# A change to a kernel

A Trainium2 kernel in raw Bass. Each change is traced through the code before it is run; then its result is given, and at the end why.

## The inputs

The reference program's inputs, by name, type and shape:

~~~text
L0_attn_x: float32 [1, 2048, 128]
L0_attn_W1: float32 [256, 128]
L0_attn_b1: float32 [256]
L0_attn_W2: float32 [128, 256]
L0_attn_b2: float32 [128]
L0_attn_Wq: float32 [128, 128]
L0_attn_Wk: float32 [128, 128]
L0_attn_Wv: float32 [128, 128]
L0_attn_Wo: float32 [128, 128]
L0_ffn_w_gate: int32 [384, 128]
L0_ffn_w_up: int32 [384, 128]
L0_ffn_w_down: int32 [128, 384]
L0_c: float32 [1, 128]
L0_wmod: float32 [128, 768]
~~~

## The kernel

This version passes the check below. Parts that the changes do not touch are left out, as marked.

~~~python
from contextlib import ExitStack
import numpy as np
import concourse.bass as bass
from concourse import mybir
F32, BF16, I32 = mybir.dt.float32, mybir.dt.bfloat16, mybir.dt.int32
ALU = mybir.AluOpType
ACT = mybir.ActivationFunctionType
AX = mybir.AxisListType
T, D, H = 2048, 128, 16
DH = D // H
P = 128
NT = T // P
BT = 512
NB = T // BT
TPB = BT // P
GH = 4
NG = H // GH
VW = 2 * DH
PARTS = 3
SHIFT_ROW = 96
HID = 384
NM = HID // P
MH = 2 * D // P
STEPS = NG * NT
EPS, LN_EPS = 1e-6, 1e-5
FFN_SCALE = 1.0 / 127.0
HEADROOM = 48.0
ARENA = 41 * 256
# ... lines 29 to 35 stand in the diff
    def __init__(self, eng, sem, start=0):
        self.eng, self.sem, self.start, self.n = eng, sem, start, 0
    def did(self, ins):
        ins.then_inc(self.sem, 1)
        self.n += 1
    def after(self):
        self.eng.wait_ge(self.sem, self.start + self.n)
def build(nc, x, columns, wmod, fixed, w1t, w2t, w_att, wgt, wut, wdt, out):
    with ExitStack() as ctx:
        def sb(name, shape, dt=F32):
            return ctx.enter_context(nc.sbuf_tensor(name, shape, dt))
        def sem(name):
            return ctx.enter_context(nc.semaphore(name))
        q_scr = nc.dram_tensor("q_scr", (PARTS, D, T), BF16, kind="Internal").ap()
        k_scr = nc.dram_tensor("k_scr", (H, PARTS, DH, T), BF16, kind="Internal").ap()
        shift_scr = nc.dram_tensor("shift_scr", (H, PARTS, T), BF16, kind="Internal").ap()
        w1_sb = sb("w1_sb", [P, MH * P])
        w2_sb = sb("w2_sb", [P, MH, D])
        w_att_sb = sb("w_att_sb", [P, 4, D])
        wk_sb, wv_sb, wq_sb, wo_sb = (w_att_sb[:, i, :] for i in range(4))
        wmod_sb = sb("wmod_sb", [P, 6 * D])
        mod = sb("mod", [P, 6 * D])
        fixed_sb = sb("fixed_sb", [P, P + H])
        ident_sb = fixed_sb[:, 0:P]
        hs_sb = fixed_sb[:, P:P + H]
        ones_bf = sb("ones_bf", [P, T], BF16)
# ... lines 62 to 67 stand in the diff
        mhalf = sb("mhalf", [P, NT])
        wg_f, wu_f = sb("wg_f", [P, HID]), sb("wu_f", [P, HID])
        wd_f = sb("wd_f", [P, NM, D])
        x_tm = sb("x_tm", [P, NT, D])
        K_op = sb("K_op", [P, H, T], BF16)
        Q_op = sb("Q_op", [P, 2 * H * BT], BF16)
        V_op = sb("V_op", [P, NT, H * VW + VW])
        probs = sb("probs", [P, 4, 2 * BT])
        O_sb = sb("O_sb", [P, NG, BT])
        arena = sb("arena", [P, ARENA])
        at = [0]
        def tmp(words, *shape, dt=F32):
            v = arena[:, at[0]:at[0] + words]
            at[0] += words
            assert at[0] <= ARENA
            if dt != F32:
                v = v.bitcast(dt)
            if len(shape) == 2:
                v = v.rearrange("p (a b) -> p a b", a=shape[0])
            return v
        num_T = tmp(BT)
        den_T = tmp(BT)
        over = at[0]
        h_tm = tmp(NT * D, NT, D)
        sp_tm = tmp(NT * D, NT, D)
# ... lines 93 to 110 stand in the diff
        at[0] = over
        rec_T = tmp(BT)
        att_T = tmp(BT)
        junk = tmp(BT)
        x1 = tmp(BT, TPB, D)
        sp1 = tmp(BT, TPB, D)
        sq1 = tmp(BT, TPB, D)
        h2 = tmp(BT, TPB, D)
        h2_T = tmp(BT)
        th = [tmp(BT) for _ in range(NM)]
        gl = [tmp(BT) for _ in range(NM)]
        hid = tmp(NM * BT, NM, BT)
        y = tmp(BT, TPB, D)
        stat = sb("stat", [P, NT, 6])
        mv = sb("mv", [P, NT, 2])
        small = sb("small", [P, 16, NT])
        (rstd, n2, a2, y0, yc, t1, t2, rt, u, ln_u, nmr, dv0, inn, dn, fac, spare) = \
            (small[:, i, :] for i in range(16))
        kmax = sb("kmax", [P, 8])
        ok = sb("ok", [P, 3, NB])
        flag_f = sb("flag_f", [P, 4])
        flag_i = sb("flag_i", [P, 2], I32)
        mx = sb("mx", [P, TPB, H])
        ps = ctx.enter_context(nc.psum_tensor("ps", [P, 8, 512], F32))
        def bank(i):
            return ps[:, i, :]
# ... lines 137 to 143 stand in the diff
        k_stored q_stored v_done kmax_ready bound shift_ready shift_stored K_filled Q_filled Q_loaded ones_ready
        scores exped pv_done o_evac norm wo_ps h2_done h2T_ps h2T_done gate_ps up_ps gate_th
# ... lines 146 to 152 stand in the diff
        o_in = [sem(f"o_in{g}") for g in range(NG)]
        K_loaded = [sem(f"K_loaded{g}") for g in range(NG)]
        def q_slot(s):
            return lambda h: Q_op[:, bass.ds(s * (H * BT) + h * BT, BT)]
        block = ctx.enter_context(nc.Block())
        QUERY_LOADS = PARTS * PARTS + 1
        @block.sync
        def _(sp):
            xt = x.rearrange("(t p) d -> p t d", p=P)
            for b in range(NB):
                sp.dma_start(x_tm[:, TPB * b:TPB * (b + 1), :], xt[:, TPB * b:TPB * (b + 1), :]).then_inc(x_in[b], 16)
            for dst, src in ((fixed_sb[:, :], fixed), (w1_sb[:, :], w1t), (w2_sb[:, :, :], w2t),
                             (w_att_sb[:, :, :], w_att)):
                sp.dma_start(dst, src).then_inc(S["w_in"], 16)
            for dst, src in ((wg_i, wgt), (wu_i, wut), (wd_i, wdt)):
                sp.dma_start(dst, src).then_inc(S["ffn_in"], 16)
# ... lines 169 to 176 stand in the diff
                    sp.dma_start(K_op[PARTS * DH * a:PARTS * DH * (a + 1), GH * g:GH * (g + 1), :], src)\
                        .then_inc(K_loaded[g], 16)
            def load_q(slot, b, loaded):
                q3 = Q_op[:, slot * H * BT:(slot + 1) * H * BT].rearrange("p (h t) -> p h t", h=H)
                tb = slice(b * BT, (b + 1) * BT)
# ... lines 182 to 210 stand in the diff
            def gather(Bk, g):
                sp.wait_ge(S["o_evac"], NG * Bk + g + 1)
                if Bk % NB and g == 0:
                    sp.wait_ge(S["norm"], Bk)
                for j in range(GH):
                    rows = slice(GH * DH * g + DH * j, GH * DH * g + DH * (j + 1))
                    sp.dma_start(num_T[rows, :], O_sb[32 * j:32 * j + DH, g, :]).then_inc(o_in[g], 16)
                    sp.dma_start(den_T[rows, :], O_sb[32 * j + DH:32 * j + 2 * DH, g, :]).then_inc(o_in[g], 16)
            ot = out.rearrange("(t p) d -> p t d", p=P)
            def store(Bk):
                b = Bk % NB
                sp.wait_ge(S["y_ready"], Bk + 1)
                sp.dma_start(ot[:, TPB * b:TPB * (b + 1), :], y).then_inc(S["y_stored"], 16)
            def blocks(p):
                for b in range(NB):
# ... lines 226 to 228 left out
                    if b + 1 < NB:
                        if not p:
                            sp.wait_ge(q_st[b + 1], 16)
                            sp.wait_ge(shift_st[b + 1], 16)
                            sp.wait_ge(S["Q_filled"], 2)
                        sp.wait_ge(S["Q_loaded"], 16 * QUERY_LOADS * (Bk + 1))
# ... lines 235 to 241 stand in the diff
                            store(Bk - 1)
                gather(NB * (p + 1) - 1, NG - 1)
                store(NB * (p + 1) - 1)
                sp.wait_ge(S["y_stored"], 16 * NB * (p + 1))
            blocks(0)
            sp.wait_ge(S["flag_ready"], 1)
            with sp.If(sp.value_load(flag_i[0:1, 0:1], min_val=0, max_val=1)):
                sp.wait_ge(S["max_zero"], 1)
                for b in range(NB):
                    sp.wait_ge(S["max_taken"], NT * GH * b + 1)
# ... lines 252 to 261 stand in the diff
            pool.memset(half[:, :], 0.5).then_inc(S["const_ready"], 1)
            pool.memset(mhalf[:, :], -0.5).then_inc(S["const_ready"], 1)
            pool.memset(V_op[:, :, :], 1.0).then_inc(S["ones_ready"], 1)
            pool.wait_ge(S["const_ready"], 2)
# ... lines 266 to 269 left out
            def fill_k(g):
                hg = slice(GH * g, GH * (g + 1))
                pool.memset(K_op[64:96, hg, :].bitcast(F32), 0.0).then_inc(S["K_filled"], 1)
                pool.wait_ge(S["K_filled"], 2 * g + 1)
                pool.memset(K_op[96:128, hg, :].bitcast(F32), ONE_PAIR).then_inc(S["K_filled"], 1)
                pool.wait_ge(S["K_filled"], 2 * g + 2)
            pool.wait_ge(S["ones_ready"], 1)
# ... lines 277 to 282 stand in the diff
                pool.wait_ge(S["q_lo"], b + 1)
                pool.dma_start(q_scr[:, :, b * BT:(b + 1) * BT].rearrange("a f t -> f a t"), q_parts[b % 2])\
                    .then_inc(q_st[b], 16)
            pool.wait_ge(S["m2_ps"], NB)
            pool.memset(Q_op[64:128, H * BT:2 * H * BT].bitcast(F32), 0.0).then_inc(S["Q_filled"], 1)
# ... lines 288 to 294 stand in the diff
                root(small[:, 3, r4], small[:, 4, r4], mhalf[:, r4], 2 * Bk + 2, "epow_in", "epow_out")
            with pool.Fori(0, NB) as b:
                tail_roots(b)
            pool.wait_ge(S["flag_ready"], 1)
            with pool.If(pool.value_load(flag_i[0:1, 0:1], min_val=0, max_val=1)):
                pool.memset(Q_op[96:128, 0:H * BT].bitcast(F32), 0.0).then_inc(S["max_zero"], 1)
# ... lines 301 to 303 left out
        def _(act):
            act.dma_start(cols[:, 0:6], columns).then_inc(S["c_in"], 16)
            act.dma_start(wmod_sb[:, :], wmod).then_inc(S["wmod_in"], 16)
            act.wait_ge(S["c_in"], 16)
            act.activation(silu_c[:, 0:1], c_c, ACT.Exp, scale=-1.0).then_inc(S["silu_ready"], 1)
            def copy_hT(b):
                act.wait_ge(S["hT_ps"], b + 1)
                act.activation(hT[:, b, :], bank(b % 2), ACT.Identity, bias=mmu_c).then_inc(S["hT_sb"], 1)
            def tanh1(b):
                for m in range(MH):
# ... lines 314 to 323 stand in the diff
            root(rt, spare, 1)
            act.wait_ge(S["stat_ready"], 1)
# ... lines 326 to 336 stand in the diff
            root(dn, inn, 4)
            act.wait_ge(S["ln_in"], 1)
            act.activation(ln_u, u, ACT.Ln).then_inc(S["ln_out"], 1)
# ... lines 340 to 385 stand in the diff
            def block_steps(Bk, tails):
                for j in range(STEPS):
                    for half_ in range(2):
                        u = 2 * j + half_
                        act.wait_ge(S["scores"], Bk * 2 * STEPS + u + 1)
                        act.activation(probs[:, 2 * (j % 2) + half_, :], slot_bank(u % 3), ACT.Exp)\
# ... lines 392 to 397 left out
            def copy_h2(Bk):
                act.wait_ge(S["h2T_ps"], Bk + 1)
                act.activation(h2_T, M_bank, ACT.Identity).then_inc(S["h2T_done"], 1)
            def gate(Bk, m, from_bank):
                act.wait_ge(S["gate_ps"], Bk * NM + m + 1)
                act.activation(th[m], from_bank, ACT.Tanh, scale=0.5).then_inc(S["gate_th"], 1)
            def blocks(p):
# ... lines 405 to 409 left out
                for m in range(NM):
                    gate(last, m, bank(m))
# ... lines 412 to 416 left out
        def _(pe):
            pe.wait_ge(S["mod_ready"], 1)
            pe.wait_ge(S["wmod_in"], 16)
            for i in range(2):
                ins = pe.matmul(bank(6 + i)[:, 0:3 * D], silu_b[:, :], wmod_sb[:, 3 * D * i:3 * D * (i + 1)],
                                start=True, stop=True)
            ins.then_inc(S["pe_mod"], 1)
            pe.wait_ge(S["w_in"], 16 * 4)
            def transposes(src, b, done):
                for t in range(TPB):
                    ins = pe.transpose(bank(b % 2)[:, P * t:P * (t + 1)], src[:, TPB * b + t, :], ident_sb)
                ins.then_inc(S[done], 1)
            def metric_T(b):
                pe.wait_ge(S["h_ready"], b + 1)
                if b >= 2:
                    pe.wait_ge(S["hT_sb"], b - 1)
                transposes(h_tm, b, "hT_ps")
# ... lines 434 to 456 stand in the diff
                if b >= 2:
                    pe.wait_ge(S["vT_sb"], b - 1)
                transposes(sp_tm, b, "vT_ps")
            def k_of(b):
# ... lines 461 to 474 stand in the diff
                ins.then_inc(S["v_ps"], 1)
            def nk(b):
# ... lines 477 to 517 stand in the diff
                g, kt = divmod(j, NT)
                if kt == 0 and start:
                    pe.wait_ge(K_loaded[g], 16 * PARTS)
                queries = q_slot(Bk % 2)
                for half_ in range(2):
# ... lines 523 to 527 left out
                    for i in range(2):
                        h = GH * g + 2 * half_ + i
                        ins = pe.matmul(slot_bank(u % 3)[:, i, :], K_op[:, h, P * kt:P * (kt + 1)], queries(h),
                                        start=True, stop=True)
                    ins.then_inc(S["scores"], 1)
            def product(Bk, j):
# ... lines 534 to 537 left out
                for i in range(GH):
                    h = GH * g + i
                    ins = pe.matmul(O_bank[32 * i:32 * (i + 1), :], V_op[:, kt, VW * h:VW * h + 32],
                                    probs[:, 2 * (j % 2) + i // 2, BT * (i % 2):BT * (i % 2 + 1)],
                                    start=kt == 0, stop=kt == NT - 1, tile_position=(0, 32 * i))
                if kt == NT - 1:
                    ins.then_inc(S["pv_done"], 1)
            def t_wo(Bk):
                pe.wait_ge(S["norm"], Bk + 1)
                for t in range(TPB):
                    ins = pe.matmul(M_bank[:, P * t:P * (t + 1)], att_T[:, P * t:P * (t + 1)], wo_sb,
                                    start=True, stop=True)
                ins.then_inc(S["wo_ps"], 1)
            def t_transpose(Bk):
                pe.wait_ge(S["h2_done"], Bk + 1)
                for t in range(TPB):
                    ins = pe.transpose(M_bank[:, P * t:P * (t + 1)], h2[:, t, :], ident_sb)
                ins.then_inc(S["h2T_ps"], 1)
# ... lines 556 to 564 left out
            def t_down(Bk, to):
                pe.wait_ge(S["glu_done"], Bk * NM + NM)
                for t in range(TPB):
                    for m in range(NM):
                        ins = pe.matmul(to[:, P * t:P * (t + 1)], hid[:, m, P * t:P * (t + 1)], wd_f[:, m, :],
                                        start=m == 0, stop=m == NM - 1)
                ins.then_inc(S["down_ps"], 1)
# ... lines 572 to 587 left out
                        if j == AT_DOWN:
                            t_down(Bk - 1, M_bank)
            def blocks(p):
# ... lines 591 to 596 stand in the diff
                product(last, STEPS - 1)
                t_wo(last)
                t_transpose(last)
                for m in range(NM):
                    t_gate(last, m, bank(m))
                    t_up(last, m, bank(3 + m))
                if p == 0:
                    pe.wait_ge(S["flag_in"], 1)
                    pe.matmul(M_bank[0:1, 0:1], flag_f[:, 0:1], flag_f[:, 1:2], start=True, stop=True)\
                        .then_inc(S["flag_ps"], 1)
# ... lines 607 to 613 stand in the diff
                q_all = q_slot(0)
                with pe.Fori(0, NB) as b:
                    pe.wait_ge(S["max_loaded"], 16 * PARTS * PARTS * (b + 1))
                    for h in range(H):
                        for t in range(TPB):
                            pe.wait_ge(S["max_taken"], b * (H * TPB) + h * TPB + t + 1)
                            for i in range(NB):
                                ins = pe.matmul(bank(i), q_all(h)[:, P * t:P * (t + 1)],
                                                K_op[:, h, BT * i:BT * (i + 1)], start=True, stop=True)
                            ins.then_inc(S["max_scores"], 1)
                    pe.wait_ge(S["max_taken"], (b + 1) * (H * TPB) + 1)
                    for t in range(TPB):
                        ins = pe.transpose(M_bank[0:H, P * t:P * (t + 1)], mx[:, t, :], ident_sb)
                    ins.then_inc(S["max_T"], 1)
                blocks(1)
        @block.vector
        def _(dve):
# ... lines 631 to 633 left out
            def split_shift(c, sf, parts):
                c.after()
                c.did(dve.tensor_copy(parts[:, 0, :], sf))
                c.after()
                c.did(dve.tensor_tensor(sf, sf, parts[:, 0, :], ALU.subtract))
                c.after()
                c.did(dve.tensor_copy(parts[:, 1, :], sf))
                c.after()
                dve.tensor_tensor(parts[:, 2, :], sf, parts[:, 1, :], ALU.subtract).then_inc(S["shift_ready"], 1)
            def newton(dst, rough, a, tmp_):
                vec.did(dve.reciprocal(tmp_, rough))
                vec.after()
                vec.did(dve.scalar_tensor_tensor(tmp_, a, 0.5, tmp_, ALU.mult, ALU.mult))
# ... lines 647 to 652 left out
            for b in range(NB):
# ... lines 654 to 656 left out
                if b == 1:
                    dve.wait_ge(S["silu_ready"], 1)
# ... lines 659 to 662 left out
                    dve.tensor_scalar(silu_b[:, :], ones_bf[:, 0:P], silu_c[:, 0:1], c_c, ALU.mult, ALU.mult)\
                        .then_inc(S["mod_ready"], 1)
# ... lines 665 to 668 left out
            dve.tensor_scalar(spare, mv[:, :, 1], LN_EPS, None, ALU.add).then_inc(S["root_in"], 1)
            dve.wait_ge(S["pe_mod"], 1)
# ... lines 671 to 679 left out
            dve.scalar_tensor_tensor(nmr, mv[:, :, 0], -1.0, rstd, ALU.mult, ALU.mult).then_inc(S["stat_ready"], 1)
# ... lines 681 to 690 left out
            for b in range(NB):
# ... lines 692 to 695 left out
                dve.tensor_tensor(hb, hb, row3(0, TPB), ALU.add).then_inc(S["h_ready"], 1)
# ... lines 697 to 704 left out
            dve.tensor_scalar(a2, n2, 1.0, EPS, ALU.add, ALU.add).then_inc(S["root_in"], 1)
# ... lines 706 to 711 left out
            dve.scalar_tensor_tensor(t2, yc, 1.0, t1, ALU.add, ALU.mult).then_inc(S["root_in"], 1)
            vec.did(dve.tensor_tensor(dv0, y0, yc, ALU.subtract))
            vec.after()
            dve.wait_ge(S["root_in"], 3)
            vec.did(dve.tensor_tensor(t1, dv0, dv0, ALU.mult))
            vec.after()
            vec.did(dve.tensor_tensor(t1, n2, t1, ALU.subtract))
# ... lines 719 to 723 left out
            dve.tensor_tensor(u, yc, rt, ALU.add).then_inc(S["ln_in"], 1)
            dve.wait_ge(S["root_out"], 4)
            newton(dn, dn, inn, t1)
            vec.did(dve.tensor_scalar(t1, dn, EPS, None, ALU.add))
# ... lines 728 to 731 left out
            vec.did(dve.scalar_tensor_tensor(fac, ln_u, 0.001, fac, ALU.max, ALU.mult))
            vec.after()
            vec.did(dve.tensor_tensor(sp_tm[:, :, 0], dv0, fac, ALU.mult))
            for b in range(NB):
                for t in range(TPB * b, TPB * (b + 1)):
                    ins = dve.tensor_scalar(sp_tm[:, t, 1:D], sp_tm[:, t, 1:D], fac[:, t:t + 1], None, ALU.mult)
                    if t % TPB < TPB - 1:
                        vec.did(ins)
                ins.then_inc(S["v_ready"], 1)
            def metric(b):
                dve.wait_ge(S["m2_sb"], b + 1)
                vec.did(dve.tensor_scalar(g_fm[:, b, :], g_fm[:, b, :], 0.1, eta_c, ALU.mult, ALU.add))
                vec.after()
                vec.did(dve.scalar_tensor_tensor(g_fm[:, b, :], g_fm[:, b, :], -1.0, g_fm[:, b, :],
                                                 ALU.mult, ALU.max))
# ... lines 747 to 818 stand in the diff
                    dve.wait_ge(o_in[g], 16 * 2 * GH * Bk)
                dve.tensor_copy(O_sb[:, g, :], O_bank).then_inc(S["o_evac"], 1)
            TAIL_STEPS = 29
            class Tail:
# ... lines 823 to 825 left out
                def normalise(self):
# ... lines 827 to 829 left out
                    c.did(dve.reciprocal(rec_T, den_T))
                    c.did(dve.tensor_scalar(junk, den_T, SUM_FLOOR, None, ALU.is_ge, ALU.min, accum_out=ok[:, 1, 0:1]))
                    c.after()
                    dve.tensor_tensor(att_T, num_T, rec_T, ALU.mult).then_inc(S["norm"], 1)
                    c.did(dve.tensor_scalar(junk, num_T, BIG, None, ALU.is_le, ALU.min, accum_out=ok[:, 1, 1:2]))
                    c.after()
                    c.did(dve.tensor_scalar(junk, num_T, -BIG, None, ALU.is_ge, ALU.min, accum_out=ok[:, 1, 2:3]))
                    c.after()
                    c.did(dve.tensor_tensor(ok[:, 0, 0:3], ok[:, 0, 0:3], ok[:, 1, 0:3], ALU.min))
                def residual(self):
# ... lines 840 to 844 left out
                    c.did(dve.tensor_scalar(flat, M_bank, 0.1, 8.0, ALU.mult, ALU.min))
# ... lines 846 to 848 left out
                    for t in range(TPB):
                        c.did(dve.tensor_tensor_reduce(sq1[:, t, 1:D], sp1[:, t, 1:D], sp1[:, t, 1:D], 1.0, 0.0,
                                                       ALU.mult, ALU.add, var[:, t:t + 1]))
                    c.after()
                    dve.tensor_scalar(arg, var, 1.0, EPS, ALU.add, ALU.add).then_inc(S["epow_in"], 1)
# ... lines 854 to 867 left out
                    dve.tensor_scalar(var, mv[:, r4, 1], LN_EPS, None, ALU.add).then_inc(S["epow_in"], 1)
# ... lines 869 to 875 left out
                    dve.tensor_tensor(h2, h2, row3(3, TPB), ALU.add).then_inc(S["h2_done"], 1)
                def gated(self, m, gates):
                    n = self.Bk * NM + m
                    dve.wait_ge(S["gate_th"], n + 1)
                    dve.scalar_tensor_tensor(gl[m], th[m], 1.0, gates, ALU.add, ALU.mult).then_inc(S["gated"], 1)
                def glu(self, m, ups):
# ... lines 882 to 884 left out
                    dve.tensor_tensor(hid[:, m, :], ups, gl[m], ALU.mult).then_inc(S["glu_done"], 1)
                def result(self, downs):
# ... lines 887 to 892 left out
                    dve.tensor_tensor(y, y, x1, ALU.add).then_inc(S["y_ready"], 1)
                    assert c.n == TAIL_STEPS, c.n
            def blocks(p):
                for g in range(NG - 1):
                    evacuate(NB * p, g)
                if p == 0:
                    for b in range(NB):
                        dve.wait_ge(q_st[b], 16)
                        dve.wait_ge(shift_st[b], 16)
# ... lines 902 to 917 left out
                if p == 0:
                    tail.c.after()
                    dve.tensor_reduce(flag_f[:, 0:1], ok[:, 0, 0:3], AX.X, ALU.min).then_inc(S["flag_in"], 1)
                tail.residual()
                for m in range(NM):
                    tail.gated(m, bank(m))
                    tail.glu(m, bank(3 + m))
# ... lines 925 to 928 left out
                tail.result(bank(6))
# ... lines 930 to 932 left out
            with dve.If(dve.value_load(flag_i[0:1, 0:1], min_val=0, max_val=1)):
                MAX_STEPS = 4
                with dve.Fori(0, NB) as b:
                    for h in range(H):
                        for t in range(TPB):
                            dve.wait_ge(S["max_scores"], b * (H * TPB) + h * TPB + t + 1)
                            dve.tensor_reduce(mx[:, t, h:h + 1], ps[:, 0:NB, :], AX.XY, ALU.max)\
                                .then_inc(S["max_taken"], 1)
# ... lines 941 to 947 stand in the diff
_NAMES = ["x", "columns", "wmod", "fixed", "w1t", "w2t", "w_att", "wgt", "wut", "wdt"]
def kernel(**inputs):
    import concourse.bacc as _bacc
# ... lines 951 to 956 left out
    heads = np.repeat(np.eye(H, dtype=np.float32), DH, axis=0)
    lay = {
        "x": a["L0_attn_x"][0],
        "columns": np.concatenate([a["L0_attn_b1"].reshape(MH, P).T, a["L0_attn_b2"].reshape(D, 1), eta, -mu,
# ... lines 961 to 964 left out
        "w2t": a["L0_attn_W2"].T.reshape(MH, P, D).transpose(1, 0, 2),
# ... lines 966 to 979 left out
~~~

## The check

Each version is built for the chip and then run in the instruction-level simulator with its race detector on. The run must end, and the outputs must be finite and agree with the reference within bounds. A version can fail by a data race, a semaphore race, a deadlock, NaN or inf, wrong values, a read of memory that it has not written, or a refusal by the build. The simulator fills memory that was never written with NaN and refuses most reads of bytes that still belong to an earlier tile.

## Change 1, to the kernel above

~~~diff
--- before.py
+++ after.py
@@ -29,7 +29,7 @@
 SUM_FLOOR = 2.0 ** -86
 BIG = 1.0e38
 AT_WO, AT_TR, AT_GATE, AT_UP, AT_DOWN = 7, 14, (18, 22, 27), (20, 25, 30), 37
-NQ_BANK = (7, 0, 1, 4)
+M1_BANK, M2_BANK, NQ_BANK = ((2, 3), (4, 5), (6, 7), (7, 6)), (6, 7, 6, 7), (2, 3, 4, 5)
 AT_Q = (4, 12, 20)
 ONE_PAIR = float(np.array([0x3F803F80], np.uint32).view(np.float32)[0])
 class Chain:
@@ -62,6 +62,7 @@
         cols = sb("cols", [P, 8])
         b1_c, b2_c, eta_c, mmu_c, c_c, eta_s = cols[:, 0:2], cols[:, 2:3], cols[:, 3:4], cols[:, 4:5], cols[:, 5:6], \
             cols[:, 6:7]
+        hs_bf = sb("hs_bf", [P, H], BF16)
         silu_c = sb("silu_c", [P, 2])
         silu_b = sb("silu_b", [P, P])
         half = sb("half", [P, NT])
@@ -93,18 +94,20 @@
         g_fm = tmp(NB * BT, NB, BT)
         q_parts = [tmp(PARTS * BT // 2, PARTS, BT, dt=BF16) for _ in range(2)]
         shift_f = [O_sb[0:H, b, :] for b in range(NB)]
-        shift_parts = [tmp(PARTS * BT // 2, PARTS, BT, dt=BF16)[0:H, :, :] for _ in range(2)]
+        shift_bf = tmp(NB * BT // 2, NB, BT, dt=BF16)[0:H, :, :]
+        shift_parts = shift_bf[:, 0:PARTS, :]
         vT = h_tm.rearrange("p (b a) d -> p b (a d)", b=NB)
         spare_sp = sp_tm.rearrange("p (b a) d -> p b (a d)", b=NB)
-        qf, rq = spare_sp[:, 0, :], spare_sp[:, 1, :]
-        sqqs = [num_T, den_T]
+        qfs = [spare_sp[:, 0, :], spare_sp[:, 1, :]]
+        rqs = [spare_sp[:, 2, :], spare_sp[:, 3, :]]
+        sqqs = [v[:, BT // 2 * i:BT // 2 * (i + 1)].bitcast(BF16) for v in (num_T, den_T) for i in range(2)]
         second = Q_op[:, H * BT:2 * H * BT].bitcast(F32)
         hT = second[:, 0:NB * BT].rearrange("p (a b) -> p a b", a=NB)
         m1s = second[:, NB * BT:NB * BT + 2 * MH * BT].rearrange("p (a m b) -> p a m b", a=2, m=MH)
         k_parts = [probs[:, i, 0:PARTS * BT // 2].bitcast(BF16).rearrange("p (a b) -> p a b", a=PARTS)
-                   for i in range(2)]
+                   for i in range(2)] + [tmp(PARTS * BT // 2, PARTS, BT, dt=BF16)]
         rks = [probs[:, 2, 0:BT], probs[:, 2, BT:2 * BT]]
-        sqks = [probs[:, 3, 0:BT], probs[:, 3, BT:2 * BT]]
+        sqks = [probs[:, 3, BT // 2 * b:BT // 2 * (b + 1)].bitcast(BF16) for b in range(NB)]
         junk2 = probs[:, 3, BT:2 * BT]
         wg_i, wu_i = wg_f[:, :].bitcast(I32), wu_f[:, :].bitcast(I32)
         wd_i = wd_f[:, :, :].rearrange("p a b -> p (a b)").bitcast(I32)
@@ -137,7 +140,7 @@
         def slot_bank(s):
             return ps[:, 2 * s:2 * s + 2, :]
         O_bank, M_bank = bank(6), bank(7)
-        names = """c_in wmod_in w_in ffn_in const_ready pe_mod mod_ready silu_ready ffn_ready
+        names = """c_in wmod_in w_in hs_ready ffn_in const_ready pe_mod mod_ready silu_ready ffn_ready
         vec root_in root_out stat_ready xn_done ln_in ln_out h_ready v_ready
         hT_ps hT_sb m1_ps m1_sb m2_ps m2_sb vT_ps vT_sb k_ps q_ps v_ps
         k_hi k_res k_mid k_lo q_f q_hi q_res q_mid q_lo k_sq q_sq nk_ps nk_done nq_ps
@@ -146,7 +149,7 @@
         gated glu_done down_ps y_ready y_stored tail epow_in epow_out flag_in flag_ps flag_ready
         max_loaded shift_saved max_zero max_scores max_taken max_T""".split()
         S = {n: sem(n) for n in names}
-        k_st = [[sem(f"k_st{i}{n}") for n in range(PARTS)] for i in range(2)]
+        k_st = [[sem(f"k_st{i}{n}") for n in range(PARTS)] for i in range(3)]
         q_st = [sem(f"q_st{b}") for b in range(NB)]
         shift_st = [sem(f"shift_st{b}") for b in range(NB)]
         x_in = [sem(f"x_in{b}") for b in range(NB)]
@@ -169,8 +172,8 @@
             def store_k(b):
                 for n, part in enumerate(("k_hi", "k_mid", "k_lo")):
                     sp.wait_ge(S[part], b + 1)
-                    sp.dma_start(k_scr[:, n, :, b * BT:(b + 1) * BT], k_parts[b % 2][:, n, :])\
-                        .then_inc(k_st[b % 2][n], 16)
+                    sp.dma_start(k_scr[:, n, :, b * BT:(b + 1) * BT], k_parts[b % 3][:, n, :])\
+                        .then_inc(k_st[b % 3][n], 16)
             def load_k(g):
                 src = k_scr[GH * g:GH * (g + 1), :, :, :].rearrange("h a i t -> (a i) h t")
                 for a in range(PARTS):
@@ -182,29 +185,27 @@
                 for s in range(PARTS * PARTS):
                     src = q_scr[s // PARTS, :, tb].rearrange("(h i) t -> i h t", i=DH)
                     sp.dma_start(q3[DH * s:DH * (s + 1), :, :], src).then_inc(loaded, 16)
-            def load_shift(slot, b, loaded):
+            def load_shift(slot, b, loaded, parts):
                 q3 = Q_op[:, slot * H * BT:(slot + 1) * H * BT].rearrange("p (h t) -> p h t", h=H)
                 tb = slice(b * BT, (b + 1) * BT)
-                sp.dma_start(q3[SHIFT_ROW:SHIFT_ROW + PARTS, :, :],
-                             shift_scr[:, :, tb].rearrange("h a t -> a h t")).then_inc(loaded, 16)
-            store_k(0)
+                sp.dma_start(q3[SHIFT_ROW:SHIFT_ROW + parts, :, :],
+                             shift_scr[:, 0:parts, tb].rearrange("h a t -> a h t")).then_inc(loaded, 16)
+            for b in range(NB):
+                store_k(b)
+            sp.wait_ge(S["K_filled"], 2)
+            for i in range(3):
+                for n in range(PARTS):
+                    sp.wait_ge(k_st[i][n], 16 * len(range(i, NB, 3)))
+            load_k(0)
             sp.wait_ge(S["q_lo"], 1)
             sp.dma_start(q_scr[:, :, 0:BT].rearrange("a f t -> f a t"), q_parts[0]).then_inc(q_st[0], 16)
-            store_k(1)
             sp.wait_ge(q_st[0], 16)
             sp.wait_ge(S["Q_filled"], 1)
             load_q(0, 0, S["Q_loaded"])
-            for b in range(2, NB):
-                store_k(b)
-            for i in range(2):
-                for n in range(PARTS):
-                    sp.wait_ge(k_st[i][n], 16 * NB // 2)
-            sp.wait_ge(S["K_filled"], 2)
-            load_k(0)
             sp.wait_ge(S["shift_ready"], 1)
-            sp.dma_start(shift_scr[:, :, 0:BT], shift_parts[0]).then_inc(shift_st[0], 16)
+            sp.dma_start(shift_scr[:, 0, 0:BT], shift_bf[:, 0, :]).then_inc(shift_st[0], 16)
             sp.wait_ge(shift_st[0], 16)
-            load_shift(0, 0, S["Q_loaded"])
+            load_shift(0, 0, S["Q_loaded"], 1)
             for g in range(1, NG):
                 sp.wait_ge(S["K_filled"], 2 * (g + 1))
                 load_k(g)
@@ -235,7 +236,7 @@
                         if Bk:
                             sp.wait_ge(S["scores"], 2 * STEPS * Bk)
                         load_q((b + 1) % 2, b + 1, S["Q_loaded"])
-                        load_shift((b + 1) % 2, b + 1, S["Q_loaded"])
+                        load_shift((b + 1) % 2, b + 1, S["Q_loaded"], PARTS if p else 1)
                     for g in range(NG - 1):
                         gather(Bk, g)
                         if b and g == 1:
@@ -252,10 +253,10 @@
                     load_q(0, b, S["max_loaded"])
                     sp.wait_ge(S["max_loaded"], 16 * PARTS * PARTS * (b + 1))
                     sp.wait_ge(S["shift_ready"], NB + b + 1)
-                    sp.dma_start(shift_scr[:, :, b * BT:(b + 1) * BT], shift_parts[0]).then_inc(S["shift_saved"], 16)
+                    sp.dma_start(shift_scr[:, :, b * BT:(b + 1) * BT], shift_parts).then_inc(S["shift_saved"], 16)
                     sp.wait_ge(S["shift_saved"], 16 * (b + 1))
                 load_q(0, 0, S["Q_loaded"])
-                load_shift(0, 0, S["Q_loaded"])
+                load_shift(0, 0, S["Q_loaded"], PARTS)
                 blocks(1)
         @block.gpsimd
         def _(pool):
@@ -277,6 +278,9 @@
             fill_k(0)
             pool.memset(Q_op[64:128, 0:H * BT].bitcast(F32), 0.0).then_inc(S["Q_filled"], 1)
             pool.wait_ge(S["Q_filled"], 1)
+            pool.wait_ge(S["w_in"], 16 * 4)
+            pool.tensor_copy(hs_bf[:, :], hs_sb).then_inc(S["hs_ready"], 1)
+            pool.wait_ge(S["hs_ready"], 1)
             for g in range(1, NG):
                 fill_k(g)
             for b in range(1, NB):
@@ -288,7 +292,7 @@
             pool.wait_ge(S["Q_filled"], 2)
             for b in range(1, NB):
                 pool.wait_ge(S["shift_ready"], b + 1)
-                pool.dma_start(shift_scr[:, :, b * BT:(b + 1) * BT], shift_parts[b % 2]).then_inc(shift_st[b], 16)
+                pool.dma_start(shift_scr[:, 0, b * BT:(b + 1) * BT], shift_bf[:, b, :]).then_inc(shift_st[b], 16)
             def tail_roots(Bk):
                 r4 = slice(0, TPB)
                 root(small[:, 1, r4], small[:, 2, r4], half[:, r4], 2 * Bk + 1, "epow_in", "epow_out")
@@ -314,10 +318,10 @@
                     act.wait_ge(S["m1_ps"], MH * b + m + 1)
                     if b >= 2:
                         act.wait_ge(S["m2_ps"], b - 1)
-                    act.activation(m1s[:, b % 2, m, :], bank(2 + m), ACT.Tanh, bias=b1_c[:, m:m + 1]).then_inc(S["m1_sb"], 1)
+                    act.activation(m1s[:, b % 2, m, :], bank(M1_BANK[b][m]), ACT.Tanh, bias=b1_c[:, m:m + 1]).then_inc(S["m1_sb"], 1)
             def tanh2(b):
                 act.wait_ge(S["m2_ps"], b + 1)
-                act.activation(g_fm[:, b, :], bank(4 + b % 2), ACT.Tanh, bias=b2_c).then_inc(S["m2_sb"], 1)
+                act.activation(g_fm[:, b, :], bank(M2_BANK[b]), ACT.Tanh, bias=b2_c).then_inc(S["m2_sb"], 1)
             def root(dst, src, n):
                 act.wait_ge(S["root_in"], n)
                 act.activation(dst, src, ACT.Sqrt).then_inc(S["root_out"], 1)
@@ -326,11 +330,7 @@
             for t in range(NT):
                 act.activation(h_tm[:, t, :], x_tm[:, t, :], ACT.Identity, scale=rstd[:, t:t + 1],
                                bias=nmr[:, t:t + 1]).then_inc(S["xn_done"], 1)
-            copy_hT(0)
-            copy_hT(1)
-            tanh1(0)
-            tanh2(0)
-            for b in range(2, NB):
+            for b in range(NB):
                 copy_hT(b)
             root(y0, a2, 2)
             root(rt, t2, 3)
@@ -340,46 +340,56 @@
             def copy_vT(b):
                 act.wait_ge(S["vT_ps"], b + 1)
                 act.activation(vT[:, b, :], bank(b % 2), ACT.Identity).then_inc(S["vT_sb"], 1)
-            def k_split(b):
-                i = b % 2
+            def k_split1(b):
                 act.wait_ge(S["k_ps"], b + 1)
-                if b >= 2:
+                if b == 3:
                     for n in range(PARTS):
-                        act.wait_ge(k_st[i][n], 16)
-                    act.wait_ge(S["nk_ps"], b - 1)
-                act.activation(k_parts[i][:, 0, :], bank(2 + i), ACT.Identity).then_inc(S["k_hi"], 1)
-                act.activation(sqks[i], bank(2 + i), ACT.Square).then_inc(S["k_sq"], 1)
+                        act.wait_ge(k_st[0][n], 16)
+                act.activation(k_parts[b % 3][:, 0, :], bank(2 + b % 2), ACT.Identity).then_inc(S["k_hi"], 1)
+                act.activation(sqks[b], bank(2 + b % 2), ACT.Square).then_inc(S["k_sq"], 1)
+            def k_split2(b):
                 act.wait_ge(S["k_res"], b + 1)
-                act.activation(k_parts[i][:, 1, :], rks[i], ACT.Identity).then_inc(S["k_mid"], 1)
-            def q_split(b):
+                act.activation(k_parts[b % 3][:, 1, :], rks[b % 2], ACT.Identity).then_inc(S["k_mid"], 1)
+            def q_split1(b):
                 act.wait_ge(S["q_f"], b + 1)
                 if b >= 2:
                     act.wait_ge(q_st[b - 2], 16)
-                    act.wait_ge(S["nq_ps"], b - 1)
-                act.activation(q_parts[b % 2][:, 0, :], qf, ACT.Identity).then_inc(S["q_hi"], 1)
-                act.activation(sqqs[b % 2], qf, ACT.Square).then_inc(S["q_sq"], 1)
+                act.activation(q_parts[b % 2][:, 0, :], qfs[b % 2], ACT.Identity).then_inc(S["q_hi"], 1)
+                act.activation(sqqs[b], qfs[b % 2], ACT.Square).then_inc(S["q_sq"], 1)
+            def q_split2(b):
                 act.wait_ge(S["q_res"], b + 1)
-                act.activation(q_parts[b % 2][:, 1, :], rq, ACT.Identity).then_inc(S["q_mid"], 1)
+                act.activation(q_parts[b % 2][:, 1, :], rqs[b % 2], ACT.Identity).then_inc(S["q_mid"], 1)
             def bound(b):
                 act.wait_ge(S["nq_ps"], b + 1)
                 act.wait_ge(S["kmax_ready"], 1)
                 act.activation(shift_f[b], bank(NQ_BANK[b])[0:H, :], ACT.Sqrt, scale=kmax[0:H, NB:NB + 1])\
                     .then_inc(S["bound"], 1)
+            tanh1(0)
+            tanh1(1)
+            tanh2(0)
             copy_vT(0)
-            for b in range(NB):
-                if b + 1 < NB:
-                    copy_vT(b + 1)
-                k_split(b)
-                if b == 0:
-                    q_split(0)
-            tanh1(1)
             tanh2(1)
+            copy_vT(1)
+            k_split1(0)
+            copy_vT(2)
+            k_split2(0)
+            k_split1(1)
+            tanh1(2)
+            k_split2(1)
+            copy_vT(3)
+            k_split1(2)
+            tanh2(2)
+            k_split2(2)
+            k_split1(3)
+            tanh1(3)
+            k_split2(3)
+            q_split1(0)
+            q_split2(0)
+            tanh2(3)
             bound(0)
-            for b in range(2, NB):
-                tanh1(b)
-                tanh2(b)
-                q_split(b - 1)
-            q_split(NB - 1)
+            for b in range(1, NB):
+                q_split1(b)
+                q_split2(b)
             for b in range(1, NB):
                 bound(b)
             act.wait_ge(S["q_lo"], NB)
@@ -434,23 +444,22 @@
             def metric(b):
                 pe.wait_ge(S["hT_sb"], b + 1)
                 for m in range(MH):
-                    if b:
-                        pe.wait_ge(S["m1_sb"], MH * (b - 1) + m + 1)
-                    pe.matmul(bank(2 + m), w1_sb[:, P * m:P * (m + 1)], hT[:, b, :], start=True, stop=True)\
+                    if b == 2:
+                        pe.wait_ge(S["m2_sb"], m + 1)
+                    if b == 3:
+                        pe.wait_ge(*((S["m1_sb"], MH * b) if m == 0 else (S["m2_sb"], b)))
+                    pe.matmul(bank(M1_BANK[b][m]), w1_sb[:, P * m:P * (m + 1)], hT[:, b, :], start=True, stop=True)\
                         .then_inc(S["m1_ps"], 1)
             def metric2(b):
                 pe.wait_ge(S["m1_sb"], MH * (b + 1))
-                if b >= 2:
-                    pe.wait_ge(S["m2_sb"], b - 1)
                 for m in range(MH):
-                    ins = pe.matmul(bank(4 + b % 2), w2_sb[:, m, :], m1s[:, b % 2, m, :], start=m == 0, stop=m == MH - 1)
+                    ins = pe.matmul(bank(M2_BANK[b]), w2_sb[:, m, :], m1s[:, b % 2, m, :],
+                                    start=m == 0, stop=m == MH - 1)
                 ins.then_inc(S["m2_ps"], 1)
-            metric_T(0)
-            metric_T(1)
+            for b in range(NB):
+                metric_T(b)
             metric(0)
-            metric2(0)
-            for b in range(2, NB):
-                metric_T(b)
+            metric(1)
             def v_T(b):
                 pe.wait_ge(S["v_ready"], b + 1)
                 pe.wait_ge(S["hT_sb"], NB)
@@ -461,14 +470,10 @@
                 pe.wait_ge(S["vT_sb"], b + 1)
                 if b >= 2:
                     pe.wait_ge(S["k_res"], b - 1)
-                else:
-                    pe.wait_ge(S["m1_sb"], MH)
                 pe.matmul(bank(2 + b % 2), wk_sb, vT[:, b, :], start=True, stop=True).then_inc(S["k_ps"], 1)
             def v_of(b):
                 if b >= 2:
                     pe.wait_ge(S["v_done"], b - 1)
-                else:
-                    pe.wait_ge(S["m2_sb"], 1)
                 for t in range(TPB):
                     ins = pe.matmul(bank(4 + b % 2)[:, P * t:P * (t + 1)], vT[:, b, P * t:P * (t + 1)], wv_sb,
                                     start=True, stop=True)
@@ -477,41 +482,43 @@
                 pe.wait_ge(S["k_sq"], b + 1)
                 if b:
                     pe.wait_ge(S["nk_done"], b)
-                pe.matmul(bank(6)[0:H, :], hs_sb, sqks[b % 2], start=True, stop=True).then_inc(S["nk_ps"], 1)
+                pe.matmul(bank(0)[0:H, :], hs_bf[:, :], sqks[b], start=True, stop=True).then_inc(S["nk_ps"], 1)
             def q_of(b):
-                if b == 1:
-                    pe.wait_ge(S["nk_done"], NB)
-                if b >= 2:
+                if b:
                     pe.wait_ge(S["q_f"], b)
-                pe.matmul(bank(6 if b else 7), wq_sb, vT[:, b, :], start=True, stop=True).then_inc(S["q_ps"], 1)
+                pe.matmul(bank(1), wq_sb, vT[:, b, :], start=True, stop=True).then_inc(S["q_ps"], 1)
             def nq(b):
                 pe.wait_ge(S["q_sq"], b + 1)
-                if NQ_BANK[b] == 4:
-                    pe.wait_ge(S["m2_sb"], NB)
-                pe.matmul(bank(NQ_BANK[b])[0:H, :], hs_sb, sqqs[b % 2], start=True, stop=True).then_inc(S["nq_ps"], 1)
+                pe.matmul(bank(NQ_BANK[b])[0:H, :], hs_bf[:, :], sqqs[b], start=True, stop=True).then_inc(S["nq_ps"], 1)
+            metric2(0)
             v_T(0)
-            for b in range(NB):
-                if b + 1 < NB:
-                    v_T(b + 1)
-                k_of(b)
-                v_of(b)
-                if b == 0:
-                    q_of(0)
-                else:
-                    nk(b - 1)
-                if b == 1:
-                    nq(0)
-            nk(NB - 1)
+            metric2(1)
+            v_T(1)
+            k_of(0)
+            v_of(0)
+            k_of(1)
+            v_of(1)
+            v_T(2)
+            metric(2)
+            v_T(3)
+            k_of(2)
+            v_of(2)
+            metric2(2)
+            k_of(3)
+            v_of(3)
             pe.wait_ge(S["vT_sb"], NB)
+            pe.wait_ge(S["hs_ready"], 1)
+            nk(0)
+            q_of(0)
+            metric(3)
+            for b in range(1, NB):
+                nk(b)
             pe.wait_ge(S["k_res"], NB)
             pe.wait_ge(S["v_done"], NB)
+            nq(0)
+            metric2(3)
             for b in range(1, NB):
-                metric(b)
-                metric2(b)
-                if b >= 2:
-                    q_of(b - 1)
-            q_of(NB - 1)
-            for b in range(1, NB):
+                q_of(b)
                 nq(b)
             def score(Bk, j):
                 start = isinstance(Bk, int) and Bk == 0
@@ -591,6 +598,8 @@
                 first, last = NB * p, NB * (p + 1) - 1
                 pe.wait_ge(S["Q_loaded"], 16 * QUERY_LOADS * (first + 1))
                 block_steps(first, False)
+                if p == 0:
+                    pe.wait_ge(S["ffn_ready"], 3)
                 with pe.Fori(first + 1, last + 1) as Bk:
                     pe.wait_ge(S["Q_loaded"], 16 * QUERY_LOADS * (Bk + 1))
                     block_steps(Bk, True)
@@ -607,7 +616,6 @@
                 t_down(last, bank(6))
             for done in ("vT_sb", "k_res", "v_done", "nk_done", "q_f", "bound"):
                 pe.wait_ge(S[done], NB)
-            pe.wait_ge(S["ffn_ready"], 3)
             blocks(0)
             pe.wait_ge(S["flag_ready"], 1)
             with pe.If(pe.value_load(flag_i[0:1, 0:1], min_val=0, max_val=1)):
@@ -747,72 +755,85 @@
                 vec.after()
             def queries(b):
                 dve.wait_ge(S["q_ps"], b + 1)
-                if b:
-                    dve.wait_ge(S["q_sq"], b)
-                    dve.wait_ge(S["q_res"], b)
-                dve.scalar_tensor_tensor(qf, bank(6 if b else 7), eta_s, g_fm[:, b, :], ALU.mult, ALU.mult)\
+                if b >= 2:
+                    dve.wait_ge(S["q_sq"], b - 1)
+                    dve.wait_ge(S["q_res"], b - 1)
+                dve.scalar_tensor_tensor(qfs[b % 2], bank(1), eta_s, g_fm[:, b, :], ALU.mult, ALU.mult)\
                     .then_inc(S["q_f"], 1)
+            def queries_rest(b):
                 dve.wait_ge(S["q_hi"], b + 1)
-                if b:
-                    dve.wait_ge(S["q_mid"], b)
+                if b >= 2:
+                    dve.wait_ge(S["q_mid"], b - 1)
+                    dve.wait_ge(S["q_lo"], b - 1)
                 dve.wait_ge(S["q_f"], b + 1)
-                dve.tensor_tensor(rq, qf, q_parts[b % 2][:, 0, :], ALU.subtract).then_inc(S["q_res"], 1)
+                dve.tensor_tensor(rqs[b % 2], qfs[b % 2], q_parts[b % 2][:, 0, :], ALU.subtract)\
+                    .then_inc(S["q_res"], 1)
             def queries_low(b):
                 dve.wait_ge(S["q_mid"], b + 1)
-                dve.tensor_tensor(q_parts[b % 2][:, 2, :], rq, q_parts[b % 2][:, 1, :], ALU.subtract)\
+                dve.wait_ge(S["q_res"], b + 1)
+                dve.tensor_tensor(q_parts[b % 2][:, 2, :], rqs[b % 2], q_parts[b % 2][:, 1, :], ALU.subtract)\
                     .then_inc(S["q_lo"], 1)
             def k_max(b):
                 dve.wait_ge(S["nk_ps"], b + 1)
-                dve.tensor_reduce(kmax[0:H, b:b + 1], bank(6)[0:H, :], AX.X, ALU.max).then_inc(S["nk_done"], 1)
+                dve.tensor_reduce(kmax[0:H, b:b + 1], bank(0)[0:H, :], AX.X, ALU.max).then_inc(S["nk_done"], 1)
             def shift(b):
                 dve.wait_ge(S["bound"], b + 1)
-                vec.did(dve.tensor_scalar(shift_f[b], shift_f[b], -1.0 - 1e-5, HEADROOM, ALU.mult, ALU.add))
-                if b >= 2:
-                    dve.wait_ge(shift_st[b - 2], 16)
-                split_shift(vec, shift_f[b], shift_parts[b % 2])
+                dve.tensor_scalar(shift_bf[:, b, :], shift_f[b], -1.0 - 2.0 ** -7, HEADROOM, ALU.mult, ALU.add)\
+                    .then_inc(S["shift_ready"], 1)
             vec.did(dve.tensor_scalar(eta_s, eta_c, DH ** -0.5, None, ALU.mult))
-            metric(0)
-            dve.wait_ge(S["ones_ready"], 1)
-            for b in range(NB):
-                i = b % 2
+            def k_rest(b):
                 dve.wait_ge(S["k_sq"], b + 1)
                 if b >= 2:
                     dve.wait_ge(S["k_mid"], b - 1)
                     dve.wait_ge(S["k_lo"], b - 1)
-                dve.tensor_tensor(rks[i], bank(2 + i), k_parts[i][:, 0, :], ALU.subtract).then_inc(S["k_res"], 1)
+                dve.tensor_tensor(rks[b % 2], bank(2 + b % 2), k_parts[b % 3][:, 0, :], ALU.subtract)\
+                    .then_inc(S["k_res"], 1)
+            def k_low(b):
+                dve.wait_ge(S["k_mid"], b + 1)
+                dve.wait_ge(S["k_res"], b + 1)
+                dve.tensor_tensor(k_parts[b % 3][:, 2, :], rks[b % 2], k_parts[b % 3][:, 1, :], ALU.subtract)\
+                    .then_inc(S["k_lo"], 1)
+            def values(b):
                 dve.wait_ge(S["v_ps"], b + 1)
                 for t in range(TPB):
                     ins = dve.tensor_copy(
                         V_op[:, TPB * b + t, 0:H * VW].rearrange("p (h w) -> p h w", h=H)[:, :, 0:DH],
-                        bank(4 + i)[:, P * t:P * (t + 1)].rearrange("p (h i) -> p h i", h=H))
+                        bank(4 + b % 2)[:, P * t:P * (t + 1)].rearrange("p (h i) -> p h i", h=H))
                     if t < TPB - 1:
                         vec.did(ins)
                 ins.then_inc(S["v_done"], 1)
-                dve.wait_ge(S["k_mid"], b + 1)
-                dve.wait_ge(S["k_res"], b + 1)
-                dve.tensor_tensor(k_parts[i][:, 2, :], rks[i], k_parts[i][:, 1, :], ALU.subtract)\
-                    .then_inc(S["k_lo"], 1)
-                if b == 0:
-                    queries(0)
-                    queries_low(0)
-                else:
-                    k_max(b - 1)
-            k_max(NB - 1)
+            dve.wait_ge(S["ones_ready"], 1)
+            for b in range(NB):
+                k_rest(b)
+                values(b)
+                k_low(b)
+                if b < 3:
+                    metric(b)
+            k_max(0)
+            queries(0)
+            k_max(1)
+            queries_rest(0)
+            k_max(2)
+            k_max(3)
+            queries_low(0)
             dve.wait_ge(S["nk_done"], NB)
             dve.tensor_reduce(kmax[0:H, NB:NB + 1], kmax[0:H, 0:NB], AX.X, ALU.max).then_inc(S["kmax_ready"], 1)
+            queries(1)
+            queries_rest(1)
+            shift(0)
+            metric(3)
+            queries_low(1)
+            for b in range(2, NB):
+                queries(b)
+                queries_rest(b)
+                queries_low(b)
+            for b in range(1, NB):
+                shift(b)
             dve.wait_ge(S["ffn_in"], 16 * 3)
-            vec.after()
-            shift(0)
-            for b in range(1, NB):
-                metric(b)
-                queries(b)
-                queries_low(b)
             dve.tensor_scalar(wg_f[:, :], wg_i, FFN_SCALE, None, ALU.mult).then_inc(S["ffn_ready"], 1)
             dve.tensor_scalar(wu_f[:, :], wu_i, FFN_SCALE, None, ALU.mult).then_inc(S["ffn_ready"], 1)
             dve.tensor_scalar(wd_f[:, :, :].rearrange("p a b -> p (a b)"), wd_i, FFN_SCALE, 0.5, ALU.mult, ALU.mult)\
                 .then_inc(S["ffn_ready"], 1)
-            for b in range(1, NB):
-                shift(b)
             def evacuate(Bk, g):
                 dve.wait_ge(S["pv_done"], Bk * NG + g + 1)
                 if not (isinstance(Bk, int) and Bk == 0):
@@ -941,7 +962,7 @@
                     c = Chain(dve, S["vec"], b * MAX_STEPS + vec.n)
                     dve.wait_ge(S["max_T"], b + 1)
                     c.did(dve.tensor_scalar(shift_f[0], M_bank[0:H, :], -1.0, None, ALU.mult))
-                    split_shift(c, shift_f[0], shift_parts[0])
+                    split_shift(c, shift_f[0], shift_parts)
                     assert c.n == MAX_STEPS
                     dve.wait_ge(S["shift_saved"], 16 * (b + 1))
                 blocks(1)
~~~

### Trace

1. Hunks in order.
   - Constants: `M1_BANK`, `M2_BANK` and a new `NQ_BANK`.
   - Buffers: `hs_bf`; `shift_bf` for four blocks; two `qfs` and two `rqs`; four bf16 `sqqs` and four bf16 `sqks`; a third `k_parts`.
   - Semaphores: `hs_ready`, and `k_st` grows from 6 to 9.
   - SP: `store_k` uses b % 3, all k stores come first, and `load_shift` takes a row count.
   - Pool: copies `hs_sb` to `hs_bf` and stores only part 0 of the shift.
   - ACT, PE, DVE: reordered, with split helpers.
   - PE: the `ffn_ready` wait moves behind block 0's steps.
   - Fallback: `shift_parts` is one buffer.

2. Arena space, in words. `over` is 1024; `h_tm`, `sp_tm` and `g_fm` are 2048 each (7168); `q_parts` 1536 (8704); `shift_bf` 1024 (9728); the third `k_parts` 768 (10496). `ARENA` is 41*256 = 10496, so `at[0] <= ARENA` holds with equality. The tail layout ends at 10240.

3. SBUF bytes per partition.
   - Weights, `mod`, `fixed_sb`, `ones_bf` and FFN: 19520. `x_tm` 8192, `K_op` 65536, `Q_op` 32768, `V_op` 17408, `probs` 16384, `O_sb` 8192, arena 41984: running total 209984.
   - `stat`, `mv`, `small` 1536; `cols`, silu and halves 680; `kmax`, `ok`, flags, `mx` 360; `hs_bf` 32: about 212592.
   - The Trainium skill gives about 208 KiB usable on trn2, 212992 bytes. Rounding the small tensors up to 32 bytes adds about 80, so it fits. There are 113 semaphores.

4. PSUM banks on PE.
   - `metric(0)` writes 2,3 and `metric(1)` writes 4,5, both fresh. `metric2(0)` writes 6 and `metric2(1)` writes 7 after `m1_sb` 2 and 4. The modulation in 6,7 precedes `h_ready`; its evacuation lines are left out.
   - `k_of(0)`, `k_of(1)` reuse 2,3 behind `m1_sb` 2. `v_of(0)`, `v_of(1)` reuse 4,5 behind `metric2(1)`'s wait for 4, so the removed else branches are replaced.
   - `metric(2)` writes 6 after `m2_sb` 1 and 7 after 2. `metric2(2)` writes 6 after `m1_sb` 6.
   - `metric(3)` m=0 writes 7 after `m1_sb` 6; m=1 writes 6 after `m2_sb` 3. `metric2(3)` overwrites 7 after `m1_sb` 8.
   - `nk` in 0 and `q_of` in 1 follow `vT_sb` 4, then `nk_done` and `q_f`. `nq` in 2..5 follows `k_res` 4 and `v_done` 4.
   - Before scores, `nk_done`, `q_f` and `bound` are 4. Bank 7's last `tanh2` is covered because `queries(3)` follows `metric(3)`'s `m2_sb` 4.

5. Do the three orders deadlock?
   - ACT: `tanh1(0)`, `tanh1(1)`, `tanh2(0)`, `copy_vT(0)`, `tanh2(1)`, `copy_vT(1)` need only PE up to `v_T(1)`. `k_split1(0)` gives `k_sq` 1; DVE's `k_rest(0)` gives `k_res` 1.
   - Middle: `tanh1(2)` needs `metric(2)`, which needs `m2_sb` 2, already given. `k_split2(1)` needs `k_rest(1)`, after `metric(0)` on DVE (`m2_sb` 1). `tanh2(2)` needs `metric2(2)`, after `v_of(2)` (`v_done` 1). `k_split1(3)` needs `k_of(3)` and `k_st[0]` 16, given by SP's `store_k(0)`.
   - Late: `tanh1(3)` needs `metric(3)`, behind `nk(0)` and `hs_ready`; Pool reaches the copy without needing PE. `q_split1(0)` needs `queries(0)`, behind `k_max(0)`. `queries(1)` needs `q_of(1)`, after `nq(0)` and `metric2(3)`. `queries_rest(1)` needs `q_hi` 2, behind `bound(0)`, which needs `kmax_ready`, set earlier.
   - Last: `q_split1(2)` needs `q_st[0]`; SP reaches it after the k stores and `load_k(0)`, neither of which needs q. `q_split1(3)` needs `q_st[1]`, from Pool after `q_lo` 2. No cycle.

6. K buffers. b=3 returns to `k_parts[0]`. ACT has waited for all three `k_st[0]` at 16; the last of their sends follows `k_lo` 1, and `k_res` 1 was waited for in `k_split2(0)`. SP's totals are 32, 16, 16, matching `len(range(i, NB, 3))`. The second increments follow b=3's parts, so the wait at 16 cannot be met by them. `rks` reuse waits for `k_mid` and `k_lo` of b-2.

7. Q buffers. `qfs` reuse waits for `q_sq` and `q_res` b-1; `rqs` for `q_mid` and `q_lo` b-1. `q_parts` slot 2 is rewritten after `q_mid` b+1, hence after ACT's `q_st[b - 2]`. `qfs` and `rqs` alias `sp_tm`; `q_ps` 1 lies after every `v_T`. `sqqs` and `sqks` are separate per block, so the dropped `nq_ps`/`nk_ps` waits are not needed.

8. Shift rows. With one row loaded, what is in rows 97 and 98? `Q_op[64:128, ...]` is zeroed in both slots (`Q_filled` 1 and 2), so they add zero against the ones in K. In the fallback `max_zero` clears slot 0 and three rows are loaded after `shift_saved`. `shift_ready` is 4 after the first pass, as `NB + b + 1` expects. `split_shift` still makes four `did` calls.

9. Is `shift(1)`'s read of `O_sb[0:16, 1, :]` ordered before `evacuate(0, 1)` writes it, now that the `vec.after()` calls have gone? Both are on VectorE, whose queue the Trainium skill calls strict FIFO, and a drain separates start times. It warns that this does not make a read-after-write safe; this is write-after-read. `shift(0)` is closed outright: `shift_ready` 1, `shift_st[0]`, `Q_loaded`, scores, `pv_done`. For 1 and 2, PE must see O_bank evacuated before group 1, which would feed a later VectorE completion into `pv_done` 2; that line is left out. A small doubt remains.

10. `shift_bf` aliases `hid`. DVE waits for every `shift_st[b]` in `blocks(0)` before the tail. The third `k_parts` aliases `y`, far behind `K_loaded`.

11. `ffn_ready` moved: `block_steps(first, False)` runs no tail, and the wait stands before the loop that does gates. VectorE scales the weights in place after `ffn_in` 48.

12. Values and legality. `hs_bf` holds a 0/1 head matrix, exact in bf16; bf16 pairs with bf16 in matmuls writing fp32 PSUM. Squares round by up to about 2^-8, as does the bf16 shift; `-1.0 - 2.0 ** -7` covers both, and the shift cancels between numerator and denominator. The Pool copy touches SBUF only, after `w_in` 64.

13. No fault was found. The riskiest new accesses are the bank 6/7 swaps in `metric(3)`, closed by `(S["m1_sb"], MH * b) if m == 0 else (S["m2_sb"], b)`; the residue is the write-after-read of step 9. The forecast is a pass.

Verdict before the run: it passes the check (chance of passing: 80 in 100).

### Result

The version passed the check.

## Why change 1 passed

A near version deadlocked:

~~~text
DeadlockException: Deadlock detected!
simulate(): machine quiescent with 7 timeline(s) still parked — deadlock:
  Core 0: DVE waits for ACT, ACT waits for PE, PE waits for DVE.
  The program has branches, so an instruction said to be still to come may never run.
  Core 0: DVE is stuck at I-7086 (EventSemaphore, just before kernel.py:793): k_mid (Sem132) is 3 and must be >= 4. ACT I-793 (Activation, kernel.py:352) would add 1, but comes 4 instructions after I-787, where ACT is stuck.
[cut]
~~~

From that version to this one:

~~~diff
--- before.py
+++ after.py
@@ -385,6 +385,6 @@
             k_split2(3)
             q_split1(0)
+            q_split2(0)
             tanh2(3)
-            q_split2(0)
             bound(0)
             for b in range(1, NB):
@@ -509,8 +509,9 @@
             pe.wait_ge(S["vT_sb"], NB)
             pe.wait_ge(S["hs_ready"], 1)
+            nk(0)
             q_of(0)
-            for b in range(NB):
+            metric(3)
+            for b in range(1, NB):
                 nk(b)
-            metric(3)
             pe.wait_ge(S["k_res"], NB)
             pe.wait_ge(S["v_done"], NB)
@@ -809,11 +810,11 @@
                 if b < 3:
                     metric(b)
+            k_max(0)
             queries(0)
-            k_max(0)
+            k_max(1)
             queries_rest(0)
-            k_max(1)
+            k_max(2)
+            k_max(3)
             queries_low(0)
-            for b in range(2, NB):
-                k_max(b)
             dve.wait_ge(S["nk_done"], NB)
             dve.tensor_reduce(kmax[0:H, NB:NB + 1], kmax[0:H, 0:NB], AX.X, ALU.max).then_inc(S["kmax_ready"], 1)
~~~

The change could most easily have broken in the cross-engine order of the last `tanh1`/`k_split` group, b = 3. ACT runs `tanh1(3)` before `k_split2(3)`, so `k_mid` 4 depends on PE's `metric(3)`. DVE needs `k_mid` 4 in `k_low(3)`, before any `k_max`. PE's `nk(b)` for b ≥ 1 waits `nk_done` ≥ b, which only `k_max` raises. So `metric(3)` must precede `nk(1)` on PE. The passing order `nk(0)`, `q_of(0)`, `metric(3)` does this: `nk(0)` and `q_of(0)` carry no such wait.

In the near version all four `nk` came before `metric(3)`. The message fits: DVE waits at `k_mid` 3 of 4, and ACT is stuck four instructions short of the activation that adds 1, likely in `tanh1(3)`; PE is likely in `nk(1)`.

A second cycle, not run, stood behind it. `nk(3)` needed `k_max(2)`, placed after `queries_low(0)`. That needed `q_split2(0)`, placed after `tanh2(3)`, which needed `metric2(3)`, itself after `nk(3)`. `q_split2(0)` before `tanh2(3)`, and all `k_max` before `queries_low(0)`, each cut it.

The rule comes from the code: each engine's instructions are stopped behind an unmet wait. The message confirms the cycle.

On a chip. No chip run of this version is shown, and a pass in the simulator leaves that open.

The trace in hindsight. Step 5 decided it: it walked the ACT, PE and DVE orders and found no cycle, noting `metric(3)` "behind nk(0)". It did not set `nk(1)`'s `nk_done` wait against `k_low(3)`, where the near version locked; step 13 named the bank 6/7 swaps as the riskiest place instead.

Step 8 is false in "`split_shift` still makes four `did` calls": it makes three. The fourth is the caller's `tensor_scalar`, giving `MAX_STEPS` 4.

Recounted and right: 10496 arena words, 212592 bytes, 113 semaphores, `k_st` totals 32, 16, 16.

The doubt in step 9 rested on a left-out line; the pass clears it for the simulator only. Step 4's modulation banks and step 11's tail-free `block_steps` also rest partly on left-out lines.

To carry over. When instruction streams of several engines are interleaved anew, follow each wait to its increment and list everything queued before that increment on its engine, for the last trip too. Here the matmul group feeding `tanh1(3)` had to stand ahead of `nk(1)`, whose release lies behind `k_low(3)`.
